# A change to a kernel

A Trainium2 kernel in raw Bass. Each change is traced through the code before it is run; then its result is given, and at the end why.

## The reference

~~~python
import numpy as np
import jax
import jax.numpy as jnp
def _softmax(x, axis=-1):
    return jax.nn.softmax(x, axis=axis)
def _gelu(x):
    return jax.nn.gelu(x, approximate=True)
def _silu(x):
    return jax.nn.silu(x)
def _sigmoid(x):
    return jax.nn.sigmoid(x)
def _layernorm(x, axis=-1, eps=1e-05):
    m = jnp.mean(x, axis=axis, keepdims=True)
    v = jnp.var(x, axis=axis, keepdims=True)
    return (x - m) / jnp.sqrt(v + eps)
def _scatter_add(tgt, idx, src, axis=0):
    return tgt.at[idx].add(src)
def _segment_sum(src, seg, n):
    return jax.ops.segment_sum(src, seg, n)
kernel_name = 'mk_macaron_d1_jaxref_r8_867f2d'
def setup_inputs(seed: int=0):
    np.random.seed(seed)
    _w = jnp.asarray
    def _L0_attn_setup():
        import jax, jax.numpy as jnp
        import numpy as np
        B, L, D = (2, 256, 128)
        H, HD = (16, 64)
        LD = 32
        key = jax.random.key(seed)
        ks = jax.random.split(key, 6)
        s = lambda fan_in: 1.0 / np.sqrt(fan_in)
        x_bld = jax.random.normal(ks[0], (B, L, D), dtype=jnp.float32)
        Wq = jax.random.normal(ks[1], (D, H, HD), dtype=jnp.float32) * s(D)
        Wkv_down = jax.random.normal(ks[2], (D, LD), dtype=jnp.float32) * s(D)
        Wk_up = jax.random.normal(ks[3], (LD, H, HD), dtype=jnp.float32) * s(LD)
        Wv_up = jax.random.normal(ks[4], (LD, H, HD), dtype=jnp.float32) * s(LD)
        Wout = jax.random.normal(ks[5], (H, HD, D), dtype=jnp.float32) * s(H * HD)
        return {'x_bld': x_bld, 'Wq': Wq, 'Wkv_down': Wkv_down, 'Wk_up': Wk_up, 'Wv_up': Wv_up, 'Wout': Wout}
    _L0_attn_in = _L0_attn_setup()
    def _L0_ffn_setup():
        import jax, jax.numpy as jnp
        import numpy as np
        INT4_QMAX = 7.0
        def simulate_quantize_int4(w):
            scale = jnp.max(jnp.abs(w)) / INT4_QMAX
            q = jnp.clip(jnp.round(w / scale), -8.0, 7.0)
            return q * scale
        key = jax.random.key(seed)
        k_x, k_w, k_bias, k_a, k_b = jax.random.split(key, 5)
        d_in, features, rank = (128, 128, 16)
        x = jax.random.normal(k_x, (4, 1024, d_in), dtype=jnp.float32)
        kernel = jax.random.normal(k_w, (d_in, features), dtype=jnp.float32)
        bias = jax.random.normal(k_bias, (features,), dtype=jnp.float32)
        a = jax.random.normal(k_a, (d_in, rank), dtype=jnp.float32) * (1.0 / np.sqrt(d_in))
        b = jax.random.normal(k_b, (rank, features), dtype=jnp.float32) * 0.01
        return {'x': x, 'kernel': kernel, 'bias': bias, 'a': a, 'b': b}
    _L0_ffn_in = _L0_ffn_setup()
    _d = {'L0_attn_x_bld': _L0_attn_in['x_bld'], 'L0_attn_Wq': _L0_attn_in['Wq'], 'L0_attn_Wkv_down': _L0_attn_in['Wkv_down'], 'L0_attn_Wk_up': _L0_attn_in['Wk_up'], 'L0_attn_Wv_up': _L0_attn_in['Wv_up'], 'L0_attn_Wout': _L0_attn_in['Wout'], 'L0_ffn_kernel': _L0_ffn_in['kernel'], 'L0_ffn_bias': _L0_ffn_in['bias'], 'L0_ffn_a': _L0_ffn_in['a'], 'L0_ffn_b': _L0_ffn_in['b']}
    _x0 = _d['L0_attn_x_bld']
    _d['L0_attn_x_bld'] = jax.random.normal(jax.random.fold_in(jax.random.key(seed), 1), (16, 512, 128), dtype=_x0.dtype)
    del _x0
    return _d
def reference(L0_attn_x_bld, L0_attn_Wq, L0_attn_Wkv_down, L0_attn_Wk_up, L0_attn_Wv_up, L0_attn_Wout, L0_ffn_kernel, L0_ffn_bias, L0_ffn_a, L0_ffn_b):
    def _L0_attn_ref(x_bld, Wq, Wkv_down, Wk_up, Wv_up, Wout):
        import jax, jax.numpy as jnp
        import numpy as np
        B, L, D = (2, 256, 128)
        H, HD = (16, 64)
        LD = 32
        q_blhd = jnp.einsum('bld,dhk->blhk', x_bld, Wq)
        latent_bll = jnp.einsum('bld,dc->blc', x_bld, Wkv_down)
        k_blhd = jnp.einsum('blc,chk->blhk', latent_bll, Wk_up)
        v_blhd = jnp.einsum('blc,chk->blhk', latent_bll, Wv_up)
        attn = jnp.einsum('bqhd,bkhd->bhqk', q_blhd, k_blhd) / jnp.sqrt(jnp.asarray(HD, dtype=x_bld.dtype))
        l = x_bld.shape[1]
        mask = (jnp.arange(l)[None, :] <= jnp.arange(l)[:, None])[None, None]
        neg_inf = jnp.finfo(attn.dtype).min
        attn = jax.nn.softmax(jnp.where(mask, attn, neg_inf), axis=-1)
        y_blhd = jnp.einsum('bhqk,bkhd->bqhd', attn, v_blhd)
        return jnp.einsum('bqhd,hdo->bqo', y_blhd, Wout)
    def _L0_ffn_ref(x, kernel, bias, a, b):
        import jax, jax.numpy as jnp
        import numpy as np
        INT4_QMAX = 7.0
        def simulate_quantize_int4(w):
            scale = jnp.max(jnp.abs(w)) / INT4_QMAX
            q = jnp.clip(jnp.round(w / scale), -8.0, 7.0)
            return q * scale
        w = simulate_quantize_int4(kernel)
        y = jnp.einsum('bsd,df->bsf', x, w) + bias
        lora = jnp.einsum('bsr,rf->bsf', jnp.einsum('bsd,dr->bsr', x, a), b)
        return y + lora
    x = L0_attn_x_bld
    x = x + 0.5 * _L0_ffn_ref(_layernorm(x, axis=-1), L0_ffn_kernel, L0_ffn_bias, L0_ffn_a, L0_ffn_b)
    x = x + _L0_attn_ref(_layernorm(x, axis=-1), L0_attn_Wq, L0_attn_Wkv_down, L0_attn_Wk_up, L0_attn_Wv_up, L0_attn_Wout)
    x = x + 0.5 * _L0_ffn_ref(_layernorm(x, axis=-1), L0_ffn_kernel, L0_ffn_bias, L0_ffn_a, L0_ffn_b)
    return x
_drawn_inputs = setup_inputs
def setup_inputs(seed=0):
    import zlib
    import numpy as np
    out = dict(_drawn_inputs(seed))
    spreads = {}
    factors = {'L0_ffn_a': 8.0, 'L0_ffn_b': 8.0}
    for name, (base, spread) in spreads.items():
        noise = np.random.default_rng([zlib.crc32(name.encode()), seed]).standard_normal(out[name].shape)
        drawn = base * np.exp(spread * noise) if base else spread * noise
        out[name] = jnp.asarray(drawn.astype(out[name].dtype))
    for name, factor in factors.items():
        out[name] = (out[name] * factor).astype(out[name].dtype)
    return out
~~~

## The kernel

This version passes the check below. Parts that the changes do not touch are left out, as marked.

~~~python
from contextlib import ExitStack
import concourse.bass as bass
from concourse import mybir
F32 = mybir.dt.float32
F32R = mybir.dt.float32r
ALU = mybir.AluOpType
ACT = mybir.ActivationFunctionType
AX = mybir.AxisListType
P = 128
B, L, D = 16, 512, 128
H, HD, LD = 16, 64, 32
RANK = 16
TT = L // P
HG = P // LD
G = H // HG
EPS = 1e-5
QMAX = 7.0
ROUND = 1.5 * 2.0 ** 23
KS = 3 * LD
QUINT = 5
MASK_ROWS = -(-P // QUINT)
STEP_BITS = 26
KC = KS + MASK_ROWS
KM = KC + 1
KEY_BLOCKS = 8
MASK_STEPS = 2 * QUINT + 8 + 2 * TT
DIAG_BLOCK = [5, 6, 0, 4]
PLAIN_BLOCK = [1, 2, 3, 7]
F_UNITS = 9
HALF = H // 2
RING = 3
MAX_TILES = HALF * TT
HALF_UNITS = ([unit for h in (0, 4, 2, 6) for unit in (
    [(h, 3)], [(h, 2), (h, 0)], [(h + 1, 3)], [(h + 1, 2), (h + 1, 0)], [(h, 1), (h + 1, 1)])])
PAIR_UNITS = len(HALF_UNITS) // 2
A_DELAY = 4
A_ORDER = ([(0, u) for u in HALF_UNITS] + [(1, u) for u in HALF_UNITS[:A_DELAY]] + [(0, None)]
           + [(1, u) for u in HALF_UNITS[A_DELAY:]] + [(1, None)])
A_UNITS = len(A_ORDER)
MAX_T = [A_ORDER.index((half, None)) for half in range(2)]
LAST_OF_HALF = [max(v for v, (of, u) in enumerate(A_ORDER) if of == half and u) for half in range(2)]
T_UNITS = 3
EARLY_MASKS = 2
STEPS = G * TT
SHARED = [L // (L - P * j) for j in range(TT)]
SHARED = [n - n % 2 if n > 1 else 1 for n in SHARED]
GROUP_SCORES = sum(HG // n for n in SHARED)
SCORES = G * GROUP_SCORES
DMA = 16
Q_DMAS = 3 * HG // 2
def wait_batch(eng, sem, t, off, per, k):
    if isinstance(t, int):
        if t * per + off * per + k > 0:
            eng.wait_ge(sem, t * per + off * per + k)
    else:
        eng.wait_ge(sem, t * per + (off * per + k))
def nth(par):
    return DMA // 2, DMA - DMA // 2 * par
A_AT = [[], [0], [0, 3, 4, 5], [2], [0, 1, 2, 2, 4], [0, 4], [1], [2, 5], [1, 1, 2], [0, 2, 4, 5], [0, 2, 3, 5], [], [0, 2, 2, 3], [3, 5], [0, 0, 2, 5], [0, 0, 0, 3]]
assert sum(len(at) for at in A_AT) == A_UNITS - 1 and len(A_AT) == STEPS
FIRST_A_AT = [[], [0], [0, 3, 4, 5], [2], [0, 1, 2, 2, 4], [0, 4], [1], [2, 5], [1, 1, 2], [0, 2, 4, 5], [0, 2, 3, 5], [], [0, 2, 2, 3], [3, 5], [0, 0, 2, 5], [0, 0, 0, 3]]
assert [sum(len(at) for at in table) for table in (A_AT, FIRST_A_AT)] == [A_UNITS - 1] * 2
assert len(FIRST_A_AT) == STEPS
def units_at(t):
    return FIRST_A_AT if t == -1 else A_AT
def units_of(t, s):
    table = units_at(t)
    first = sum(len(at) for at in table[:s])
    return list(range(first, first + len(table[s])))
def score_unit(s, e):
    g, j = divmod(s, TT)
    return g * GROUP_SCORES + sum(HG // n for n in SHARED[:j]) + e // SHARED[j]
FRONT_AT = [0, 1, 4, 5, 8, 9, 11, 13, 14]
FIRST_FRONT_AT = [0, 1, 4, 5, 8, 9, 11, 13, 14]
MASK_AT = [1, 4, 7, 10]
TAIL_AT = [7, 10, 12]
LAG = 2
WEIGH = [[], [3, 2], [2], [2]]
WEIGH_SLOT = [0, 1, 1, 0]
WEIGH_ONES = [[], [2], [6], []]
PARTS = 2
ADD_AT = [(1, 0, 2, 0), (1, 1, 3, 0), (2, 0, 3, 1), (2, 1, 4, 0)]
NORM_AT = [4, 10]
NORM_TILES = [[0, 1], [2, 3], [], []]
FIRST_TILES = [[0], [1], [2], [3]]
SCALE_AT = [4, 5, 6, 6]
LAST_WEIGH = [[], [3, 2], [], [3, 2]]
LAST_ONES = [[], [2, 5], [], []]
BUSY = [1, 6, 9, 1]
LAST_ADD_AT = [(1, 0, 3), (1, 1, 3), (2, 0, 4), (2, 1, 4)]
WIDE_FROM = GROUP_SCORES
Y_READ = max(lag for r, lags in enumerate(WEIGH) for lag in lags if (r - lag) % TT == TT - 1)
INVERT_AT = [2]
SPREAD_AT = [4, 5]
ADDED = [1, 2]
DEN_PARTS = [3, 0]
def macaron_block(nc, x, wq, wkv_down, wk_up, wv_up, wout, ffn_w, ffn_bias, ffn_a, ffn_b, out):
    ctx = ExitStack()
    with ctx:
        def sb(name, shape, dt=F32):
            return ctx.enter_context(nc.sbuf_tensor(name, shape, dt))
        def sem(name):
            return ctx.enter_context(nc.semaphore(name))
# ... lines 104 to 109 left out
        wkv3 = sb("wkv3", [P, 3, LD])
# ... lines 111 to 113 left out
        half_bias = sb("half_bias", [P, D])
        identity = sb("identity", [P, P])
        ones = sb("ones", [P, P])
        neg_half = sb("neg_half", [P, TT])
        group_ones = sb("group_ones", [P, G * TT, LD])
        wq_t = sb("wq_t", [P, H // 2, D])
        wk_t = sb("wk_t", [P, H // 2, LD])
        wv_t = sb("wv_t", [P, H // 2, LD])
        a_t = sb("a_t", [RANK, P])
        w_query = sb("w_query", [P, H // 2, 2, LD])
        w_out = sb("w_out", [P, G, D])
        w_ffn = sb("w_ffn", [P, D])
        absmax = sb("absmax", [P, 4])
        quant = sb("quant", [P, 2, D])
        x_in = sb("x_in", [P, 2, TT, D])
        xb = sb("xb", [P, TT, D])
        x1 = sb("x1", [P, 2, TT, D])
        x1_back = sb("x1_back", [P, TT, D])
        x2 = sb("x2", [P, TT, D])
        x2b = sb("x2b", [P, TT, D])
# ... lines 134 to 138 left out
        f_shift = sb("f_shift", [P, 2, TT])
        first_shift = sb("first_shift", [P, 2, TT])
        t_stats = sb("t_stats", [P, TT, 6])
        t_mv = sb("t_mv", [P, TT, 2])
        t_var = sb("t_var", [P, TT])
        t_rstd = sb("t_rstd", [P, TT])
        t_shift = sb("t_shift", [P, 2, TT])
        xn = sb("xn", [P, TT, D])
        xn_t = sb("xn_t", [P, L])
        xn3 = sb("xn3", [P, TT, D])
        xn3_t = sb("xn3_t", [P, L])
        q_high = sb("q_high", [P, G, L], F32R)
        q_low = sb("q_low", [P, G, L], F32R)
        lat_staged = sb("lat_staged", [P, TT, LD])
        keys_staged = sb("keys_staged", [KS, L], F32R)
        q_stack = [sb(f"q_stack{i}", [KM, H, L], F32R) for i in range(2)]
        keys = [sb(f"keys{i}", [KM, KEY_BLOCKS, P], F32R) for i in range(2)]
        lat = [sb(f"lat{i}", [P, TT, LD]) for i in range(2)]
        maxima = sb("maxima", [P, H * TT])
# ... lines 158 to 164 left out
        banks = [ctx.enter_context(nc.psum_tensor(f"bank{i}", [P, L], F32)) for i in range(8)]
        mask_q = first_probs[0][KS:KC, 0, 0:P]
        mask_k = first_probs[1][KS:KC, 0, 0:P]
        ring, (aux, score0, score1, y_bank, den_bank) = banks[:RING], banks[RING:]
        wide_scores = [*ring, score1, score0]
        def score_bank(t, u):
            if t == B - 1 and u >= WIDE_FROM:
                return wide_scores[(u - WIDE_FROM) % len(wide_scores)]
            return (score0, score1)[u % 2]
        def out_tile(t, i):
            if t == B:
                return (*ring, aux)[i][:, 0:D]
            return aux[:, i * D:(i + 1) * D]
# ... lines 178 to 180 left out
        late_loaded = sem("late_loaded")
        const_made = sem("const_made")
        ones_made = sem("ones_made")
        w_pe = sem("w_pe")
        w_dve = sem("w_dve")
        w_chain = sem("w_chain")
        x_loaded = [sem("x_loaded0"), sem("x_loaded1")]
        xb_made = sem("xb_made")
        f_dve = sem("f_dve")
        f_moments = sem("f_moments")
        f_pool = sem("f_pool")
        f_rstd_made = sem("f_rstd_made")
        f_normed = sem("f_normed")
        f_full = sem("f_full")
        f_free = sem("f_free")
        qh_made = sem("qh_made")
        kh_made = sem("kh_made")
        x1_saved = [sem("x1_saved0"), sem("x1_saved1")]
        x1_loaded = sem("x1_loaded")
        q_stacked = [[sem(f"q_stacked{half}{pair}") for pair in range(2)] for half in range(2)]
        keys_landed = sem("keys_landed")
        lat_landed = sem("lat_landed")
        a_full = sem("a_full")
        a_free = sem("a_free")
        max_made = sem("max_made")
        mask_made = sem("mask_made")
        mask_kept = sem("mask_kept")
        max_landed = [sem("max_landed0"), sem("max_landed1")]
# ... lines 209 to 231 left out
        def wait_batch_alone(eng, sem, t, off, per, k):
            wait_batch(eng, sem, t, off, per, k)
            eng.sem_inc(waits_passed, 1)
        def probs_of(s):
            return later_probs[s % TT - 1] if s % TT else first_probs[s // TT % 2]
        def stages(t):
            known = isinstance(t, int)
            return [not known or 0 <= t + off < B for off in (0, 1, 2, -1)]
        def is_first(t):
            return isinstance(t, int) and t == -2
        def front_bank(t, u):
            own = (score0, score1, y_bank, den_bank)
            return own[u - 3] if is_first(t) and 3 <= u < 3 + G else aux
        def rounds(eng, one_round):
            for t in range(-2, B + 1):
                one_round(t, t % 2)
        def stack_head(eng, par, half, e):
            g0 = 2 * half
            for part, src in enumerate((q_high, q_high, q_low)):
                dst = q_stack[par][part * LD:(part + 1) * LD, g0 * HG:(g0 + 2) * HG, :]
                dst = dst.rearrange("c (g e) l -> c g e l", e=HG)[:, :, e, :]
                eng.dma_start(dst.bitcast(F32), src[e * LD:(e + 1) * LD, g0:g0 + 2, :].bitcast(F32)).then_inc(q_stacked[half][e // 2], DMA)
        def place_keys(eng, par):
            staged = keys_staged[:].rearrange("c (b k) -> c b k", k=P).bitcast(F32)
            for to, of in ((slice(1, 5), slice(0, 4)), (slice(5, 7), slice(0, 2)), (slice(0, 8, 7), slice(2, 4))):
                eng.dma_start(keys[par][0:KS, to, :].bitcast(F32), staged[:, of, :]).then_inc(keys_landed, DMA)
        block = ctx.enter_context(nc.Block())
        @block.sync
        def _(sp):
# ... lines 261 to 268 left out
            ):
                sp.dma_start(dst, src).then_inc(late_loaded, DMA)
            def one_round(t, par):
                attend, top, prep, end = stages(t)
                front_at = FIRST_FRONT_AT if t == -1 else FRONT_AT
                def place_max(half):
                    wait_batch_alone(sp, a_free, t, 1 - half, A_UNITS, MAX_T[half] + 1)
                    dst = q_stack[(1 + half + par) % 2][KC:KM, half * HALF:(half + 1) * HALF, :]
                    sp.dma_start(dst.rearrange("o h (i q) -> o (h i) q", q=P).bitcast(F32),
                                 max_t[half][:].bitcast(F32)).then_inc(max_landed[half], DMA)
                if attend:
                    place_max(1)
                if top:
                    wait_batch_alone(sp, f_free, t, 1, F_UNITS, 9)
                    wait_batch_alone(sp, pv_done, t, -1, STEPS, STEPS)
                    sp.dma_start(lat[1 - par][:], lat_staged[:]).then_inc(lat_landed, DMA)
# ... lines 285 to 292 left out
                if prep:
                    wait_batch_alone(sp, f_free, t, 2, F_UNITS, 2)
                    sp.dma_start(out_tiles[t + 2], x1[:, par]).then_inc(x1_saved[par], DMA)
                def stack_queries(half):
                    wait_batch_alone(sp, f_free, t, 2, F_UNITS, 3 + 2 * (half + 1))
                    wait_batch_alone(sp, s_full, t, 0, SCORES, SCORES // 2 * (half + 1))
                    for e in range(HG):
                        stack_head(sp, par, half, e)
# ... lines 301 to 307 left out
                if prep:
                    if not is_first(t):
                        wait_batch_alone(sp, f_free, t, 2, F_UNITS, 8)
                        wait_batch_alone(sp, s_full, t, 0, SCORES, SCORES)
                        place_keys(sp, par)
# ... lines 313 to 318 left out
        def _(pool):
            nc.gpsimd.memset(identity[:], 0.0).then_inc(const_made, 1)
            nc.gpsimd.memset(ones[:], 1.0).then_inc(const_made, 1)
            nc.gpsimd.memset(neg_half[:], -0.5).then_inc(const_made, 1)
            nc.gpsimd.memset(group_ones[:], 0.0).then_inc(const_made, 1)
            pool.wait_ge(const_made, 4)
            nc.gpsimd.affine_select(out=identity[:], in_=identity[:], compare_op=ALU.not_equal, fill=1.0, base=0,
                                    pattern=[[-1, P]], channel_multiplier=1).then_inc(const_made, 1)
            pool.wait_ge(const_made, 5)
            for r in range(QUINT):
                nc.gpsimd.memset(mask_q[:, r::QUINT], 2.0 ** (STEP_BITS * (2 - r))).then_inc(mask_made, 1)
            pool.wait_ge(mask_made, QUINT)
            nc.gpsimd.affine_select(out=mask_q, in_=mask_q, compare_op=ALU.is_ge, fill=0.0, base=0,
                                    pattern=[[1, P]], channel_multiplier=-QUINT).then_inc(mask_made, 1)
            pool.wait_ge(mask_made, QUINT + 1)
            nc.gpsimd.affine_select(out=mask_q, in_=mask_q, compare_op=ALU.is_ge, fill=0.0, base=QUINT - 1,
                                    pattern=[[-1, P]], channel_multiplier=QUINT).then_inc(mask_made, 1)
            pool.wait_ge(mask_made, QUINT + 2)
            def mask_keys():
                base = QUINT + 2
                pool.wait_ge(xb_made, 1)
                for i in range(2):
                    nc.gpsimd.memset(keys[i][KS:KM].bitcast(F32), 1.0).then_inc(mask_made, 1)
                for r in range(QUINT):
                    nc.gpsimd.memset(mask_k[:, r::QUINT], -2.0 ** (STEP_BITS * (r - 2) - 6)).then_inc(mask_made, 1)
                pool.wait_ge(mask_made, base + 2 + QUINT)
                nc.gpsimd.affine_select(out=mask_k, in_=mask_k, compare_op=ALU.is_ge, fill=-2.0 ** 74, base=QUINT - 1,
                                        pattern=[[-1, P]], channel_multiplier=QUINT).then_inc(mask_made, 1)
                pool.wait_ge(mask_made, base + 3 + QUINT)
            def place_masks():
                base = QUINT + 2
                pool.wait_ge(f_rstd_made, 2)
                for i in range(2):
                    nc.gpsimd.memset(keys[i][KS:KC].bitcast(F32), 0.0).then_inc(mask_made, 1)
                pool.wait_ge(mask_made, base + 5 + QUINT)
                nc.gpsimd.affine_select(out=mask_k, in_=mask_k, compare_op=ALU.is_ge, fill=0.0, base=0,
                                        pattern=[[1, P]], channel_multiplier=-QUINT).then_inc(mask_made, 1)
                pool.wait_ge(mask_made, base + 6 + QUINT)
                for i in range(2):
                    for block in DIAG_BLOCK:
                        nc.gpsimd.tensor_copy(keys[i][KS:KC, block, :], mask_k).then_inc(mask_made, 1)
                pool.wait_ge(mask_made, MASK_STEPS)
            def select_rows():
                for of in range(G * TT):
                    nc.gpsimd.memset(group_ones[:, of, of::G * TT], 1.0).then_inc(ones_made, 1)
                pool.wait_ge(ones_made, G * TT)
            def one_round(t, par):
                attend, top, prep, end = stages(t)
                front_at = FIRST_FRONT_AT if t == -1 else FRONT_AT
                def scale_and_bias(moments, per, off, mv, var, rstd, shift, chain, links, done):
                    wait_batch_alone(pool, moments, t, off, per, per)
                    nc.gpsimd.tensor_scalar(var, mv[:, :, 1], EPS, None, ALU.add).then_inc(chain, 1)
                    nc.gpsimd.tensor_scalar(shift[:, 0], mv[:, :, 0], -1.0, None, ALU.mult).then_inc(chain, 1)
                    wait_batch(pool, chain, t, off, links, links - 1)
                    nc.gpsimd.tensor_tensor(rstd, var, neg_half[:], ALU.pow).then_inc(chain, 1)
                    wait_batch(pool, chain, t, off, links, links)
                    nc.gpsimd.tensor_tensor(shift[:, 1], shift[:, 0], rstd, ALU.mult).then_inc(done, 1)
                def first_rstd(off):
                    wait_batch_alone(pool, f_moments, t, off, 2, 1)
                    nc.gpsimd.tensor_scalar(f_var[:, 0], f_mv[:, 0, :, 1], EPS, None, ALU.add).then_inc(f_pool, 1)
                    nc.gpsimd.tensor_scalar(first_shift[:, 0], f_mv[:, 0, :, 0], -1.0, None, ALU.mult).then_inc(f_pool, 1)
                    wait_batch(pool, f_pool, t, off, 6, 2)
                    nc.gpsimd.tensor_tensor(f_rstd[:, 0], f_var[:, 0], neg_half[:], ALU.pow).then_inc(f_pool, 1)
                    wait_batch(pool, f_pool, t, off, 6, 3)
                    nc.gpsimd.tensor_tensor(first_shift[:, 1], first_shift[:, 0], f_rstd[:, 0], ALU.mult).then_inc(f_rstd_made, 1)
                def close_y(i):
                    tile = slice(i * P, (i + 1) * P)
                    wait_batch(pool, y_free, t, -1, G, G)
                    wait_batch(pool, den_made, t, -1, G, i + 1)
                    nc.gpsimd.tensor_tensor(y_norm[:, :, tile], y_sb[:, :, tile], y_norm[:, :, tile],
                                            ALU.mult).then_inc(y_normed, 1)
                def add_probs(off, g, j, part):
                    turn = PARTS * (g * len(ADDED) + ADDED.index(j)) + part
                    wait_batch(pool, pv_done, t, off, STEPS, g * TT + 1)
                    wait_batch(pool, p_ready, t, off, STEPS, g * TT + j + 1)
                    if j != ADDED[0]:
                        wait_batch(pool, added, t, off, PARTS * G * len(ADDED), turn - PARTS + 1)
                    heads = slice(part * HG // PARTS, (part + 1) * HG // PARTS)
                    total = first_probs[g % 2][:, heads, j * P:L]
                    nc.gpsimd.tensor_tensor(total, total, later_probs[j - 1][:, heads], ALU.add).then_inc(added, 1)
                def adds(s, behind):
                    for j, part, step, at in ADD_AT:
                        if at == behind and (s - step) % TT == 0:
                            if s >= step and attend and t < B - 1:
                                add_probs(0, (s - step) // TT, j, part)
                            if s < step and end and t < B:
                                add_probs(-1, (s - step + STEPS) // TT, j, part)
                def scale_y(g):
                    wait_batch(pool, den_made, t, -1, G, g + 1)
                    if g == 0:
                        wait_batch(pool, y_free, t, -1, G, G)
                    nc.gpsimd.tensor_tensor(y_norm[:, g, :], y_sb[:, g, :], y_norm[:, g, :], ALU.mult).then_inc(y_normed, 1)
                for s in range(STEPS):
                    if is_first(t) and s == 0:
# ... lines 413 to 436 left out
                    if is_first(t) and s == 0:
                        pool.wait_ge(w_dve, 3)
                        pool.wait_ge(bias_loaded, DMA)
                        nc.gpsimd.tensor_scalar(half_bias[:], half_bias[:], 0.5, None, ALU.mult).then_inc(const_made, 1)
                        pool.wait_ge(const_made, 6)
                    if prep and s == 0:
                        wait_batch(pool, f_free, t, 1, F_UNITS, 2)
                        nc.gpsimd.tensor_tensor(xb[:], x_in[:, par], half_bias[:, None, :].broadcast_to([P, TT, D]),
                                                ALU.add).then_inc(xb_made, 1)
# ... lines 446 to 456 left out
        def _(act):
# ... lines 458 to 464 left out
            def mask_queries(i, g):
                heads = q_stack[i][KS:KC, g * HG:(g + 1) * HG, :].rearrange("r h (i q) -> r (h i) q", q=P)
                nc.scalar.activation(heads, mask_q[:, None, :].broadcast_to([MASK_ROWS, HG * TT, P]),
                                     ACT.Copy).then_inc(mask_kept, 1)
            act.wait_ge(mask_made, QUINT + 2)
            for g in range(EARLY_MASKS):
                mask_queries(0, g)
# ... lines 472 to 477 left out
            def one_round(t, par):
# ... lines 479 to 497 left out
                def read_y(off, g):
                    wait_batch(act, pv_done, t, off, STEPS, TT * (g + 1))
                    wait_batch(act, y_normed, t, off - 1, G, g + 1)
                    nc.scalar.activation(y_sb[:, g, :], y_bank[:], ACT.Copy).then_inc(y_free, 1)
                def normalise(s, e):
                    for i in NORM_TILES[e] if prep and s == NORM_AT[0] else []:
# ... lines 504 to 525 left out
                for s in range(STEPS):
                    if t == -1:
                        for g in range(G):
                            if s == MASK_AT[g]:
                                mask_queries(1, g)
                    if end and s - 1 == TAIL_AT[1]:
                        wait_batch(act, t_full, t, -1, T_UNITS, 2)
                        nc.scalar.activation(xn3_t[:], aux[:], ACT.Copy).then_inc(t_free, 1)
                    if prep and s - 1 in front_at:
                        u = front_at.index(s - 1)
                        wait_batch(act, f_full, t, 2, F_UNITS, u + 1)
                        if u in (0, 2):
                            nc.scalar.activation(xn_t[:], front_bank(t, u)[:], ACT.Copy).then_inc(f_free, 1)
                            if is_first(t) and u == 0:
                                for g in range(EARLY_MASKS, G):
                                    mask_queries(0, g)
                        elif 3 <= u < 3 + G:
                            for stacked in q_stacked[(u - 3) // 2]:
                                wait_batch(act, stacked, t, 2, Q_DMAS * DMA, 0)
                            nc.scalar.activation(q_high[:, u - 3, :], front_bank(t, u)[:], ACT.Copy).then_inc(qh_made, 1)
                        elif u == 3 + G:
                            wait_batch(act, keys_landed, t, 2, DMA, 0)
                            nc.scalar.activation(keys_staged[:], front_bank(t, u)[0:KS, :], ACT.Copy).then_inc(kh_made, 1)
                        elif u == 4 + G:
                            wait_batch(act, lat_landed, t, 2, DMA, 0)
                            nc.scalar.activation(lat_staged[:].rearrange("p i c -> p (i c)"), front_bank(t, u)[:, 0:TT * LD],
                                                 ACT.Copy).then_inc(f_free, 1)
                    if attend:
                        exp(s, 0)
# ... lines 555 to 568 left out
                if is_first(t):
                    act.wait_ge(f_free, 8)
                    place_keys(act, par)
            rounds(act, one_round)
        @block.tensor
        def _(pe):
            pe.wait_ge(ffn_loaded, 3 * DMA)
            pe.wait_ge(const_made, 5)
            nc.tensor.transpose(score0[0:RANK, 0:P], a_in[:], identity[:])
            pe.wait_ge(w_dve, 1)
            nc.tensor.transpose(score1[0:1, 0:P], absmax[:, 0:1], identity[:]).then_inc(w_pe, 1)
            pe.wait_ge(w_dve, 2)
            nc.tensor.matmul(score0[:, 0:D], a_t[:], b_in[:], start=True, stop=True)
            nc.tensor.matmul(score1[:, 0:1], ones[0:1, :], absmax[0:1, 2:3], start=True, stop=True).then_inc(w_pe, 1)
            pe.wait_ge(w_loaded, 2 * DMA)
            for j in range(H // 2):
# ... lines 585 to 587 left out
            def query_products():
                pe.wait_ge(w_dve, 4)
                for j in range(H // 2):
                    for odd in range(2):
                        rows = slice(odd * HD, (odd + 1) * HD)
                        last = nc.tensor.matmul(ring[odd][:, j * LD:(j + 1) * LD], wq_t[rows, j, :], wk_t[rows, j, :],
                                                start=True, stop=True)
                last.then_inc(w_pe, 1)
            def value_products():
                for j in range(H // 2):
                    last = nc.tensor.transpose(ring[2][:, j * LD:(j + 1) * LD], wv_in[:, j * P:(j + 1) * P],
                                               identity[0:LD, 0:LD])
                last.then_inc(w_pe, 1)
                pe.wait_ge(w_dve, 6)
                pe.wait_ge(f_free, 3 + G)
                for j in range(H // 2):
                    for odd, o_bank in enumerate((y_bank, den_bank)):
                        rows = slice(odd * HD, (odd + 1) * HD)
                        e, g = (2 * j + odd) % HG, (2 * j + odd) // HG
                        last = nc.tensor.matmul(o_bank[e * LD:(e + 1) * LD, g * D:(g + 1) * D], wv_t[rows, j, :],
                                                wout_in[rows, j, :], start=True, stop=True)
                last.then_inc(w_pe, 1)
            def one_round(t, par):
                attend, top, prep, end = stages(t)
                front_at = FIRST_FRONT_AT if t == -1 else FRONT_AT
                def score(s, e):
                    g, j = divmod(s, TT)
# ... lines 615 to 627 left out
                    nc.tensor.matmul(score_bank(t, u)[:, 0:heads * n], keys[par][:, PLAIN_BLOCK[j], :],
                                     q_stack[par][:, first:first + heads, j * P:L], start=True, stop=True).then_inc(s_full, 1)
                def weigh_latents(off, s):
                    g, j = divmod(s, TT)
                    wait_batch(pe, p_ready, t, off, STEPS, s + 1)
                    if s == 0:
                        wait_batch(pe, lat_landed, t, off, DMA, DMA)
                    if j == 0:
                        wait_batch(pe, y_free, t, off, G, g)
                    for e in range(HG):
                        last = nc.tensor.matmul(y_bank[e * LD:(e + 1) * LD, j * P:L], lat[(par + off) % 2][:, j, :],
                                         probs_of(s)[:, e, 0:L - P * j], start=(j == 0), stop=(j == TT - 1))
                    last.then_inc(pv_done, 1)
# ... lines 641 to 659 left out
                def max_unit(v):
# ... lines 661 to 665 left out
                    if unit is None:
                        wait_batch(pe, max_made, t, off, 2, half + 1)
                        nc.tensor.transpose(bank[0:MAX_TILES, 0:P], maxima[:, half * MAX_TILES:(half + 1) * MAX_TILES],
                                            identity[:]).then_inc(a_full, 1)
                        return
                    if unit in (HALF_UNITS[0], HALF_UNITS[PAIR_UNITS]):
                        wait_batch(pe, q_stacked[half][HALF_UNITS.index(unit) // PAIR_UNITS], t, 1, Q_DMAS * DMA, Q_DMAS * DMA)
                    if v == 0:
                        wait_batch(pe, keys_landed, t, 1, 3 * DMA, 3 * DMA)
                        if isinstance(t, int) and t == -1:
                            pe.wait_ge(mask_kept, G)
                            pe.wait_ge(mask_made, 2 * QUINT + 8 + TT)
                        if t == 0:
                            pe.wait_ge(mask_kept, 2 * G)
                    col = 0
                    for h, j in unit:
# ... lines 682 to 689 left out
                        n = P * (j + 1)
                        last = nc.tensor.matmul(bank[:, col:col + n], q_stack[1 - par][0:KC, half * HALF + h, j * P:(j + 1) * P],
                                                keys[1 - par][0:KC, blocks, :], start=True, stop=True)
                        col += n
                    last.then_inc(a_full, 1)
                def front_unit(u):
                    bank = front_bank(t, u)
                    if is_first(t) and u == 1:
                        pe.wait_ge(w_dve, 3)
                    if is_first(t) and u == 3 + G:
                        pe.wait_ge(late_loaded, 5 * DMA)
                    if is_first(t) and 3 <= u <= 3 + G:
                        pe.wait_ge(w_dve, 5)
                        pe.wait_ge(f_free, 3)
                    else:
                        wait_batch(pe, f_free, t, 2, F_UNITS, u)
                    turns = sum(s <= front_at[u] for s in TAIL_AT)
                    if end:
                        wait_batch(pe, t_free, t, -1, T_UNITS, turns)
                    if u in (0, 2):
                        wait_batch(pe, f_normed, t, 2, 2, 1 + u // 2)
                        for i in range(TT):
                            last = nc.tensor.transpose(bank[:, i * P:(i + 1) * P], xn[:, i, :], identity[:])
                    elif u == 1:
                        for i in range(TT):
                            last = nc.tensor.matmul(bank[:, i * D:(i + 1) * D], xn_t[:, i * P:(i + 1) * P], w_ffn[:],
                                                    start=True, stop=True)
                    elif u < 7:
                        w = w_query[:, 2 * (u - 3):2 * (u - 2)].rearrange("p j e c -> p (j e c)")
                        last = nc.tensor.matmul(bank[:], w, xn_t[:], start=True, stop=True)
                    elif u == 7:
                        last = nc.tensor.matmul(bank[0:KS, :], wkv3[:].rearrange("p r c -> p (r c)"), xn_t[:],
                                                start=True, stop=True)
                    else:
                        for i in range(TT):
                            last = nc.tensor.matmul(bank[:, i * LD:(i + 1) * LD], xn_t[:, i * P:(i + 1) * P],
                                                    wkv3[:, 0, :], start=True, stop=True)
                    last.then_inc(f_full, 1)
                def tail_waits(u):
                    wait_batch(pe, t_free, t, -1, T_UNITS, u)
                    if prep:
                        turns = sum(s < TAIL_AT[u] for s in front_at)
                        wait_batch(pe, f_free, t, 2, F_UNITS, turns)
                    elif u == 0:
                        pe.wait_ge(f_free, F_UNITS * B)
                def stay_busy(n):
                    pe.wait_ge(exp_done, B * SCORES)
                    for _ in range(n):
                        nc.tensor.matmul(score1[:, 0:L // 2], identity[:], wq_in[:, 0:L // 2], start=True, stop=True)
                def stay_busy_by_columns(n):
                    pe.wait_ge(exp_done, B * SCORES)
                    for i in range(n):
                        for e in range(HG):
                            nc.tensor.matmul(score1[e * LD:(e + 1) * LD, 0:L], identity[:, e * LD:(e + 1) * LD],
                                             wq_in[:, 0:L], start=True, stop=True)
# ... lines 745 to 794 left out
                    def max_units(slot):
                        for v, at in zip(tiles, units_at(t)[s]):
                            if at == slot:
                                max_unit(v)
# ... lines 799 to 833 left out
        def _(dve):
            dve.wait_ge(ffn_loaded, 3 * DMA)
            nc.vector.tensor_reduce(absmax[:, 0:1], ffn_in[:], AX.X, ALU.max, apply_absolute_value=True).then_inc(w_dve, 1)
            chain = [0]
            def link(ins):
                chain[0] += 1
                ins.then_inc(w_chain, 1)
                dve.wait_ge(w_chain, chain[0])
            dve.wait_ge(w_pe, 1)
            link(nc.vector.tensor_reduce(absmax[0:1, 1:2], score1[0:1, 0:P], AX.X, ALU.max))
            nc.vector.tensor_scalar(absmax[0:1, 2:3], absmax[0:1, 1:2], 1.0 / QMAX, None, ALU.mult)
            nc.vector.tensor_copy(a_t[:], score0[0:RANK, 0:P]).then_inc(w_dve, 1)
            dve.wait_ge(x_loaded[0], DMA)
            for i in range(TT):
# ... lines 848 to 856 left out
            link(nc.vector.tensor_scalar(quant[:, 0], ffn_in[:], absmax[:, 1:2], ROUND, ALU.mult, ALU.add))
            link(nc.vector.tensor_scalar(quant[:, 1], quant[:, 0], -ROUND, QMAX, ALU.add, ALU.min))
            link(nc.vector.tensor_scalar(quant[:, 0], quant[:, 1], -QMAX - 1.0, absmax[:, 3:4], ALU.max, ALU.mult))
            link(nc.vector.tensor_tensor(quant[:, 1], score0[:, 0:D], quant[:, 0], ALU.add))
            nc.vector.tensor_scalar(w_ffn[:], quant[:, 1], 0.5, None, ALU.mult).then_inc(w_dve, 1)
            dve.wait_ge(w_pe, 3)
            for i in range(2):
                nc.vector.tensor_copy(wq_t[:, i * 4:(i + 1) * 4, :].rearrange("p j d -> p (j d)"), ring[i][:])
            nc.vector.tensor_copy(wk_t[:].rearrange("p j c -> p (j c)"), ring[2][:, 0:H // 2 * LD]).then_inc(w_dve, 1)
            def keep_queries():
                dve.wait_ge(w_pe, 4)
                for odd in range(2):
                    last = nc.vector.tensor_scalar(w_query[:, :, odd, :],
                                                   ring[odd][:, 0:H // 2 * LD].rearrange("p (j c) -> p j c", c=LD),
                                                   HD ** -0.5, None, ALU.mult)
                last.then_inc(w_dve, 1)
            def keep_values():
                dve.wait_ge(w_pe, 5)
                nc.vector.tensor_copy(wv_t[:].rearrange("p j c -> p (j c)"), ring[2][:, 0:H // 2 * LD]).then_inc(w_dve, 1)
                dve.wait_ge(w_pe, 6)
                for odd, o_bank in enumerate((y_bank, den_bank)):
                    for e in (odd, odd + 2):
                        rows = slice(e * LD, (e + 1) * LD)
                        last = nc.vector.tensor_copy(w_out[rows].rearrange("p g o -> p (g o)"), o_bank[rows, :])
                last.then_inc(w_dve, 1)
            def one_round(t, par):
                attend, top, prep, end = stages(t)
                front_at = FIRST_FRONT_AT if t == -1 else FRONT_AT
                def statistics(src, stats, chain):
                    for i in range(TT):
                        last = nc.vector.bn_stats(stats[:, i, :], src[:, i, :])
                    last.then_inc(chain, 1)
                def moments(stats, mv, chain, per, k, off, done):
                    wait_batch_alone(dve, chain, t, off, per, k)
                    for i in range(TT):
                        last = nc.vector.bn_aggr(mv[:, i, :], stats[:, i, :])
                    last.then_inc(done, 1)
                def max_unit(v):
# ... lines 895 to 899 left out
                    if unit is None:
                        wait_batch(dve, max_landed[half], t, 1 - half, DMA, 0)
                        nc.vector.tensor_scalar(max_t[half][:], bank[0:MAX_TILES, 0:P], -1.0, None, ALU.mult).then_inc(a_free, 1)
                        return
                    h, j = half * HALF + unit[0][0], unit[0][1]
# ... lines 905 to 917 left out
                def last_adds(s):
                    for j, part, step in LAST_ADD_AT:
                        if (s - step) % TT == 0 and t + (0 if s >= step else -1) == B - 1:
                            off, g = (0, (s - step) // TT) if s >= step else (-1, (s - step + STEPS) // TT)
                            turn = PARTS * (g * len(ADDED) + ADDED.index(j)) + part
                            wait_batch(dve, pv_done, t, off, STEPS, g * TT + 1)
                            wait_batch(dve, p_ready, t, off, STEPS, g * TT + j + 1)
                            wait_batch(dve, added, t, off, PARTS * G * len(ADDED), turn - PARTS + 1)
                            heads = slice(part * HG // PARTS, (part + 1) * HG // PARTS)
                            total = first_probs[g % 2][:, heads, j * P:L]
                            nc.vector.tensor_tensor(total, total, later_probs[j - 1][:, heads], ALU.add).then_inc(added, 1)
                def next_statistics():
                    wait_batch(dve, x_loaded[1 - par], t, 3, *nth(1 - par))
                    statistics(x_in[:, 1 - par], f_stats[:, 0], f_dve)
                    moments(f_stats[:, 0], f_mv[:, 0], f_dve, 2, 1, 3, f_moments)
                def invert():
                    wait_batch(dve, den_done, t, -1, 2 * G, 2 * G)
                    nc.vector.reciprocal(den_inv[:], den_bank[:, 0:P]).then_inc(den_free, 1)
                def spread(g):
                    if g == 0:
                        wait_batch_alone(dve, den_free, t, -1, 1, 1)
                    for i in range(TT):
                        last = nc.vector.stream_shuffle(y_norm[:, g, i * P:(i + 1) * P], den_inv[:], [g * TT + i] * LD)
                    last.then_inc(den_made, 1)
                def closing():
                    invert()
                    wait_batch_alone(dve, den_free, t, -1, 1, 1)
                    for i in range(TT):
# ... lines 946 to 949 left out
                        if i % 2:
                            wait_batch(dve, den_made, t, -1, G, i + 1)
                            wait_batch(dve, y_free, t, -1, G, G)
                            nc.vector.tensor_tensor(y_norm[:, :, tile], y_sb[:, :, tile], y_norm[:, :, tile],
                                                    ALU.mult).then_inc(y_closed, 1)
                    wait_batch(dve, x1_loaded, t, -1, DMA, DMA)
                    for i in range(TT - 1):
# ... lines 957 to 968 left out
                for s in range(STEPS):
                    tiles = units_of(t, s) if top else []
                    if prep and s == front_at[1] + 1:
# ... lines 972 to 974 left out
                        nc.vector.tensor_tensor(x1[:, par].rearrange("p i d -> p (i d)"), aux[:],
                                                xb[:].rearrange("p i d -> p (i d)"), ALU.add).then_inc(f_free, 1)
                    if attend and end and s == TAIL_AT[0] + 1:
                        wait_batch(dve, t_full, t, -1, T_UNITS, 1)
# ... lines 979 to 987 left out
                    for v in tiles[:1]:
                        max_unit(v)
                    if t + 3 < B and s == STEPS - 3 and not is_first(t):
                        next_statistics()
                    if prep and s == front_at[1] + 1:
                        wait_batch(dve, f_free, t, 2, F_UNITS, 2)
                        statistics(x1[:, par], f_stats[:, 1], f_dve)
                        moments(f_stats[:, 1], f_mv[:, 1], f_dve, 2, 2, 2, f_moments)
                    if is_first(t) and s == front_at[1] + 1:
                        next_statistics()
                        keep_queries()
                    if attend and end and s == TAIL_AT[0] + 1:
                        wait_batch(dve, t_free, t, -1, T_UNITS, 1)
                        statistics(x2, t_stats, t_dve)
                        moments(t_stats, t_mv, t_dve, 1, 1, -1, t_moments)
                    if prep and s - 1 in front_at[3:3 + G]:
                        g = front_at.index(s - 1) - 3
                        wait_batch(dve, qh_made, t, 2, G, g + 1)
                        nc.vector.tensor_tensor(q_low[:, g, :], front_bank(t, 3 + g)[:], q_high[:, g, :].bitcast(F32),
                                                ALU.subtract).then_inc(f_free, 1)
                    if prep and s == front_at[3 + G] + 1:
                        wait_batch(dve, kh_made, t, 2, 1, 1)
                        low = keys_staged[LD:2 * LD, :]
                        nc.vector.tensor_tensor(low, front_bank(t, 3 + G)[LD:2 * LD, :], low.bitcast(F32),
                                                ALU.subtract).then_inc(f_free, 1)
                    if is_first(t) and s == front_at[4 + G] + 1:
                        keep_values()
# ... lines 1015 to 1032 left out
_INS = ['L0_attn_x_bld', 'L0_attn_Wq', 'L0_attn_Wkv_down', 'L0_attn_Wk_up', 'L0_attn_Wv_up', 'L0_attn_Wout',
        'L0_ffn_kernel', 'L0_ffn_bias', 'L0_ffn_a', 'L0_ffn_b']
_OUTS = [((16, 512, 128), 'float32')]
def kernel(**inputs):
# ... lines 1037 to 1042 left out
    for name in _INS:
        a = _np.ascontiguousarray(inputs[name])
        arrays[f"in_{name}_dram"] = a
        args.append(nc.dram_tensor(f"in_{name}_dram", a.shape, _mybir.dt.from_np(a.dtype), kind="ExternalInput").ap())
    for i, (shape, dtype) in enumerate(_OUTS):
        dt = _mybir.dt.from_np(_np.dtype(dtype))
        args.append(nc.dram_tensor(f"out_{i}_dram", shape, dt, kind="ExternalOutput").ap())
# ... lines 1050 to 1054 left out
~~~

## The check

Each version is built for the chip and then run in the instruction-level simulator with its race detector on. The run must end, and the outputs must be finite and agree with the reference within bounds. A version can fail by a data race, a semaphore race, a deadlock, NaN or inf, wrong values, a read of memory that it has not written, or a refusal by the build. The simulator fills memory that was never written with NaN and refuses most reads of bytes that still belong to an earlier tile.

## Change 1, to the kernel above

~~~diff
--- before.py
+++ after.py
@@ -19,7 +19,7 @@
 KS = 3 * LD
 QUINT = 5
 MASK_ROWS = -(-P // QUINT)
-STEP_BITS = 26
+STEP_BITS = 50
 KC = KS + MASK_ROWS
 KM = KC + 1
 KEY_BLOCKS = 8
@@ -340,9 +340,9 @@
                 for i in range(2):
                     nc.gpsimd.memset(keys[i][KS:KM].bitcast(F32), 1.0).then_inc(mask_made, 1)
                 for r in range(QUINT):
-                    nc.gpsimd.memset(mask_k[:, r::QUINT], -2.0 ** (STEP_BITS * (r - 2) - 6)).then_inc(mask_made, 1)
+                    nc.gpsimd.memset(mask_k[:, r::QUINT], -2.0 ** (STEP_BITS * (r - 2) - 26)).then_inc(mask_made, 1)
                 pool.wait_ge(mask_made, base + 2 + QUINT)
-                nc.gpsimd.affine_select(out=mask_k, in_=mask_k, compare_op=ALU.is_ge, fill=-2.0 ** 74, base=QUINT - 1,
+                nc.gpsimd.affine_select(out=mask_k, in_=mask_k, compare_op=ALU.is_ge, fill=-2.0 ** 120, base=QUINT - 1,
                                         pattern=[[-1, P]], channel_multiplier=QUINT).then_inc(mask_made, 1)
                 pool.wait_ge(mask_made, base + 3 + QUINT)
             def place_masks():
~~~

### Trace

1. Hunks.
 - Hunk 1: `STEP_BITS` goes from 26 to 50. It scales the memsets of `mask_q` (first_probs[0], rows KS:KC) and of `mask_k`. No shape depends on it.
 - Hunk 2a: the `mask_k` memset exponent offset goes from -6 to -26.
 - Hunk 2b: the `affine_select` fill goes from -2^74 to -2^120.
 - No semaphore, wait, bank or index is altered.

2. Does any count or order move? The five `mask_q` memsets, five `mask_k` memsets and the selects still do `.then_inc(mask_made, 1)`. MASK_STEPS = 2*5+8+8 = 26 is: 5 memsets + 2 selects + 2 key memsets + 5 + 1 + 2 + 1 + 8 copies = 26. Unchanged, so the waits on QUINT+2, base+2+QUINT and MASK_STEPS are met as before. This closes races and deadlock for these lines.

3. Are the new constants representable in fp32?
 - `mask_q` columns with q%5 = 0..4 receive 2^(50*(2-r)): 2^100, 2^50, 1, 2^-50, 2^-100. All are normal.
 - `mask_k` columns with k%5 = 0..4 receive -2^(50*(r-2)-26): -2^-126, -2^-76, -2^-26, -2^24, -2^74. The smallest, 2^-126, is exactly the lowest normal number.
 - The fill -2^120 is below 2^128.
 - Powers of two carry no mantissa, so the Copy into F32R `q_stack` and the `tensor_copy` into `keys` should keep them. Each operand is finite and legal.

4. Shape of the masks.
 - `mask_q`: the first select keeps q-5p >= 0, the second keeps 4-q+5p >= 0. Column q has one nonzero row, p = q//5. Row 0 holds q=0..4, row 12 holds q=60..64, row 25 holds q=125..127.
 - `mask_k`: the first select keeps k <= 5p+4 and puts the fill beyond; the second zeroes k < 5p. For p=0, columns 0..4 hold the steps and 5..127 hold -2^120.
 - A diagonal score therefore gets exactly one mask term; the other 25 are zero times finite.

5. Does the new mask still choose the right keys? With a=q%5, b=k%5 in one block, the term is -2^(50(b-a)-26). For b=a it is -2^-26, smaller than the old -2^-6; for b<a at most 2^-76; for b=a+1 it is -2^24, ample. Beyond the block with a=4 it is -2^(120-100) = -2^20, also ample. The causal pattern is intact, and the diagonal offset shrinks, so no wrong values come from weak masking.

6. Do the products stay finite? Old numbers: in-block largest 2^(26*4-6) = 2^98; beyond the block, a=0, 2^(74+52) = 2^126. Both are under 2^128. New numbers:
 - a=0, b=3: 2^(150-26) = 2^124, finite.
 - a=0, b=4: 2^100 * 2^74 = 2^174, above 2^128.
 - a=0, beyond: 2^100 * 2^120 = 2^220, above.
 - a=1, beyond: 2^50 * 2^120 = 2^170, above.
 - a=2, beyond: 2^120, finite.

 So q=0, k=4 gives -inf, as do q=0 and q=1 for every k >= 5. The middle row q=60 does the same for k >= 64, and q=125 has no b=4 column in a 128-wide block and no columns beyond, so it stays finite.

7. Which instruction meets this first? `max_unit` on the tensor engine multiplies `q_stack[1 - par][0:KC, ...]` by `keys[1 - par][0:KC, blocks, :]`, which includes the mask rows KS:KC. Lines choosing `blocks` are left out, but DIAG_BLOCK is where the masks were copied, and a causal maximum needs one diagonal block per tile. Output is FP32 in PSUM, as the Trainium skill's PSUM page states, so 2^174 cannot be held. The -inf appears at the first masked score unit of round -1, after the `mask_kept` wait.

8. Would the -inf turn into NaN? Each sum has one infinite term, always negative, so inf-inf does not occur. A maximum ignores it, as every row keeps a finite diagonal. The printed tail of `score` uses plain blocks, which hold zeros. The output could thus be finite and right; the infinity is an intermediate.

9. Weighing. Ordering, space and operand legality are unchanged. Overflow in the diagonal matmul is certain on every schedule, in every head and batch, and the check counts an infinity on the way as a failure. What remains open is whether the simulator objects to -inf that a maximum later ignores; if not, the version would pass. The forecast is that inf in the first masked scores ends the run.

Verdict before the run: it produces NaN or inf (chance of passing: 14 in 100).

### Result

The version produced NaN or inf.

~~~text
NonfiniteError: bank0 has 3175 nonfinite elements, 4.84466552734375%
~~~

## Why change 1 failed

Another version passed the same check. Against the failing version (the hunks that bear on the fault; 9 others are left out):

~~~diff
--- before.py
+++ after.py
@@ -19,7 +19,7 @@
 KS = 3 * LD
 QUINT = 5
 MASK_ROWS = -(-P // QUINT)
-STEP_BITS = 50
+STEP_BITS = 26
 KC = KS + MASK_ROWS
 KM = KC + 1
 KEY_BLOCKS = 8
@@ -340,9 +348,9 @@
                 for i in range(2):
                     nc.gpsimd.memset(keys[i][KS:KM].bitcast(F32), 1.0).then_inc(mask_made, 1)
                 for r in range(QUINT):
-                    nc.gpsimd.memset(mask_k[:, r::QUINT], -2.0 ** (STEP_BITS * (r - 2) - 26)).then_inc(mask_made, 1)
+                    nc.gpsimd.memset(mask_k[:, r::QUINT], -2.0 ** (STEP_BITS * (r - 2) - 6)).then_inc(mask_made, 1)
                 pool.wait_ge(mask_made, base + 2 + QUINT)
-                nc.gpsimd.affine_select(out=mask_k, in_=mask_k, compare_op=ALU.is_ge, fill=-2.0 ** 120, base=QUINT - 1,
+                nc.gpsimd.affine_select(out=mask_k, in_=mask_k, compare_op=ALU.is_ge, fill=-2.0 ** 74, base=QUINT - 1,
                                         pattern=[[-1, P]], channel_multiplier=QUINT).then_inc(mask_made, 1)
                 pool.wait_ge(mask_made, base + 3 + QUINT)
             def place_masks():
~~~

The product of two mask constants overflows fp32 in a matmul. With `STEP_BITS = 50`, a query of residue a = q%5 holds 2^(50(2-a)) in one row. Keys in that row hold -2^(50(b-2)-26), or the fill -2^120 beyond the block of five. fp32 ends below 2^128. Residue 0 gives 2^174 at b=4 and 2^220 beyond; residue 1 gives 2^170 beyond. All else stays at or below 2^124.

The count in one 128x128 diagonal block confirms it. Residue 0 loses 124-5p columns for p=0..24, in all 1600; residue 1 loses 123-5p, in all 1575. The sum is 3175, and 3175 of 128x512 = 65536 is the message's 4.8447%. That is one diagonal block in `bank0`, likely the first unit, `[(h, 3)]` with h = 0, which fills 512 columns in `max_unit`.

The repair restores `STEP_BITS = 26`, the offset -6 and the fill -2^74: the largest product is 2^126, so it cures the overflow. These constants protected the original too.

The finiteness rule comes from the message. On a chip (not run), a maximum would drop -inf, so results might survive; harm stays unclear.

The trace in hindsight. The forecast was right for the right cause. Step 6 decided it: 2^100 * 2^74 = 2^174, 2^100 * 2^120 = 2^220 and 2^50 * 2^120 = 2^170 recompute, as do the finite 2^124 and 2^120 and the old 2^98 and 2^126. Step 2's sum of 26, step 3's exponents and step 5's offsets also hold.

The result settles the doubt of steps 8 and 9: here the checker objects to infinity in the PSUM bank that the maximum reads, even though that maximum would drop it. Step 7 rested on left-out lines for `blocks` and the bank; the count of one diagonal block in `bank0` supports it.

To carry over. When a change rescales masks built as a product of two constants, multiply out every residue pair and the fill against 2^128, since each factor can be finite while the matmul's product is not, and here the check rejected the infinities in PSUM.
